# A change to a kernel

A Trainium2 kernel in raw Bass. Each change is traced through the code before it is run; then its result is given, and at the end why.

## The inputs

From the reference program:

~~~python
kernel_name = 'mk_xattn_ffn_d1_seqx_r2_350d89'
~~~

The reference program's inputs, by name, type and shape:

~~~text
x: float32 [16, 224, 512]
ctx_768: float32 [16, 750, 384]
L0_xattn_Wq: float32 [512, 512]
L0_xattn_Wk: float32 [512, 384]
L0_xattn_Wv: float32 [512, 384]
L0_xattn_Wo: float32 [512, 512]
L0_xattn_bo: float32 [512]
L0_ffn_w_gate: float32 [2048, 512]
L0_ffn_w_up: float32 [2048, 512]
L0_ffn_w_down: float32 [512, 2048]
~~~

## The kernel

This version passes the check below.

~~~python
import concourse.bass as bass
from concourse import mybir
from contextlib import ExitStack
fp32 = mybir.dt.float32
fp32r = mybir.dt.float32r
fp16 = mybir.dt.float16
bf16 = mybir.dt.bfloat16
int32 = mybir.dt.int32
int8 = mybir.dt.int8
ALU = mybir.AluOpType
ACT = mybir.ActivationFunctionType
AX = mybir.AxisListType
B, LQ, D = 16, 224, 512
LK, DC = 750, 384
H, HD = 4, 128
FF = 2048
TOK = B * LQ
QT, QR = 2, LQ // 2
KT, KR = 6, LK // 6
KD, KC = D // 128, DC // 128
BANK = 512
CA = 376
ATT_SCALE = float(HD) ** -0.5
LN_EPS = 1e-5
Q_EPS = 1e-5
QMAX = 127.0
ROUND = 1536.0
GUESS = 1597463007.0
NEWTON = 3
PIECE = 1024
PIECES = D * FF // 128 // PIECE
AT_ONCE = 4
HALF = 3 * PIECES // AT_ONCE
PIECE_AFTER = [5, 25, 28, 29]
assert 2 * HALF < B - 1 and AT_ONCE == len(PIECE_AFTER)
ORDER = [("S", 0, 0), ("S", 0, 1), ("V", 0), ("S", 1, 0), ("S", 1, 1), ("V", 1), ("V", 2),
         ("T", 0, 0), ("T", 0, 1), ("S", 2, 0), ("S", 2, 1), ("PV", 0),
         ("T", 1, 0), ("T", 1, 1), ("S", 3, 0), ("S", 3, 1), ("PV", 1),
         ("T", 2, 0), ("T", 2, 1), ("K", 0), ("PV", 2), ("T", 3, 0), ("T", 3, 1), ("K", 1), ("PV", 3),
         ("K", 2), ("XT", 0), ("XT", 1), ("K", 3), ("Q",), ("O", 0), ("O", 1)]
NEXT = ("K", "XT", "Q")
FIRST = [u for u in ORDER if u[0] in NEXT]
LAST = [u for u in ORDER if u[0] not in NEXT]
SPLIT = ("V", "T", "PV", "K", "XT", "Q")
UNITS = len(ORDER)
SPLITS = sum(u[0] in SPLIT for u in ORDER)
SLOTS = 4
VCHAIN = 6
PCHAIN = 4 * NEWTON - 1
assert UNITS % SLOTS == 0
class Units:
    def __init__(self, order, b=None):
        self.order = order
        ahead = order is FIRST
        self.shift = -len(FIRST) % SLOTS if ahead else 0
        self.filled_before = 0 if ahead else b * UNITS + len(FIRST)
        self.split_before = 0 if ahead else b * SPLITS + len(FIRST)
        self.splits = [u for u in order if u[0] in SPLIT]
    def __iter__(self):
        return iter(enumerate(self.order))
    def slot(self, j):
        return (j + self.shift) % SLOTS
    def filled(self, j):
        return self.filled_before + j + 1
    def split(self, unit):
        return self.split_before + self.splits.index(unit) + 1
def head_tile(b, h, q):
    return b * H * QT + h * QT + q + 1
def attention(nc, x, kvT, wqT, wkT, wvT, woT, wffn, ident_d, x1_d, ternary, wmean):
    with ExitStack() as ctx:
        def sb(name, shape, dt=fp32):
            return ctx.enter_context(nc.sbuf_tensor("a_" + name, shape, dt))
        def sem(name):
            return ctx.enter_context(nc.semaphore("a_" + name))
        weights = {"K": (wkT, KC), "Q": (wqT, KD), "V": (wvT, KC), "O": (woT, KD)}
        w_hi = {n: sb(f"w{n}_hi", [128, t, D], fp32r) for n, (_, t) in weights.items()}
        w_lo = {n: sb(f"w{n}_lo", [128, t, D], fp32r) for n, (_, t) in weights.items()}
        ident = sb("ident", [128, 128])
        kv_stage = sb("kv_stage", [128, KC, LK])
        kv_hi = sb("kv_hi", [128, KC, LK], fp32r)
        kv_lo = sb("kv_lo", [128, KC, LK], fp32r)
        k_hi = sb("k_hi", [128, H, LK], fp32r)
        k_lo = sb("k_lo", [128, H, LK], fp32r)
        v_hi = sb("v_hi", [KR, KT, D], fp32r)
        v_lo = sb("v_lo", [KR, KT, D], fp32r)
        xln = sb("xln", [QR, QT, D])
        q_hi = sb("q_hi", [128, H, LQ], fp32r)
        q_lo = sb("q_lo", [128, H, LQ], fp32r)
        probs_all = sb("probs", [128, 2 * QT * LK])
        probs = probs_all[0:QR, :].rearrange("p (a q n) -> p a q n", a=2, q=QT)
        turned = [sb(n, [128, QT * KT * QR], fp32r) for n in ("turned_hi", "turned_lo")]
        pt_flat = [z[0:KR, :].rearrange("p (t n) -> p t n", t=KT) for z in turned]
        pt_hi, pt_lo = (z[0:KR, :].rearrange("p (t q n) -> p t q n", q=QT, t=KT) for z in turned)
        xt_flat = [z[:, 0:QT * KD * QR].rearrange("p (t n) -> p t n", t=KD) for z in turned]
        xt_hi, xt_lo = (z[:, 0:QT * KD * QR].rearrange("p (t q n) -> p t q n", q=QT, t=KD) for z in turned)
        piece = sb("piece", [128, 2, PIECE])
        sums = sb("sums", [128, 3 * PIECES])
        allsums = sb("allsums", [128, 3 * PIECES])
        above_at = sb("above_at", [128, 3 * PIECES])
        below_at = sb("below_at", [128, 3 * PIECES])
        w_stage = [probs_all[:, 0:KD * D].rearrange("p (t n) -> p t n", t=KD),
                   piece[:, :, :].rearrange("p a (t n) -> p (a t) n", n=D)]
        c_hi = sb("c_hi", [128, H, LQ], fp32r)
        c_lo = sb("c_lo", [128, H, LQ], fp32r)
        xres = sb("xres", [QR, QT, D])
        stats = sb("stats", [QR, QT, 6])
        meanvar = sb("meanvar", [QR, QT, 2])
        vare = sb("vare", [QR, QT])
        half = sb("half", [QR, QT])
        rstd = sb("rstd", [QR, QT])
        newt = sb("newt", [QR, QT])
        minus_half_var = sb("minus_half_var", [QR, QT])
        one_half = sb("one_half", [QR, QT])
        negmax = sb("negmax", [QR, H * QT])
        rowsum = sb("rowsum", [QR, H * QT])
        rinv = sb("rinv", [QR, H * QT])
        psum = [ctx.enter_context(nc.psum_tensor(f"a_unit{i}", [128, 2 * BANK], fp32)) for i in range(SLOTS)]
        const_in = sem("const_in")
        piece_in = [sem(f"piece_in{i}") for i in range(2)]
        piece_used = sem("piece_used")
        below_done = sem("below_done")
        allsums_done = sem("allsums_done")
        wchain = sem("wchain")
        w_in = [sem(f"w_in{i}") for i in range(2)]
        w_hi_done = sem("w_hi_done")
        w_lo_done = sem("w_lo_done")
        stage_in = sem("stage_in")
        kv_hi_in = sem("kv_hi_in")
        kv_lo_done = sem("kv_lo_done")
        xln_in = sem("xln_in")
        xres_in = sem("xres_in")
        one_half_set = sem("one_half_set")
        guess_done = sem("guess_done")
        rstd_done = sem("rstd_done")
        xn_done = sem("xn_done")
        units_filled = sem("units_filled")
        hi_done = sem("hi_done")
        lo_done = sem("lo_done")
        max_done = sem("max_done")
        exp_done = sem("exp_done")
        rinv_done = sem("rinv_done")
        probs_done = sem("probs_done")
        x1_done = sem("x1_done")
        x1_stored = sem("x1_stored")
        vchain = sem("vchain")
        pchain = sem("pchain")
        block = ctx.enter_context(nc.Block())
        WIDE = slice(BANK - CA, BANK - CA + LK)
        TR = slice(BANK - 3 * QR, BANK + 3 * QR)
        def over_batches(engine, batch, between=None):
            with engine.Fori(0, HALF) as b:
                batch(b, False, "sum")
            if between:
                between()
            with engine.Fori(HALF, 2 * HALF) as b:
                batch(b, False, "ternary")
            with engine.Fori(2 * HALF, B - 1) as b:
                batch(b, False, None)
            batch(B - 1, True, None)
        @block.sync
        def _(sp):
            sp.sem_inc(x1_stored, 16)
            names = list(weights)
            def load_weight(i):
                src, t = weights[names[i]]
                if i >= 2:
                    sp.wait_ge(w_lo_done, i - 1)
                sp.dma_start(w_stage[i % 2][:, 0:t, :], src.rearrange("(t p) n -> p t n", p=128))\
                  .then_inc(w_in[i % 2], 16)
            def load_stage(b):
                sp.dma_start(kv_stage[:], kvT[bass.ds(b, 1), :, :].rearrange("a (t p) n -> p (a t) n", p=128))\
                  .then_inc(stage_in, 16)
            def load_x(dst, b, signal):
                sp.dma_start(dst[:], x[bass.ds(b * LQ, LQ), :].rearrange("(t p) n -> p t n", p=QR))\
                  .then_inc(signal, 16)
            load_weight(0)
            load_stage(0)
            load_x(xln, 0, xln_in)
            load_weight(1)
            sp.dma_start(ident[:], ident_d).then_inc(const_in, 16)
            load_weight(2)
            load_weight(3)
            sp.wait_ge(w_lo_done, 4)
            def load_piece(b, k, pieces):
                if pieces:
                    sp.wait_ge(piece_used, AT_ONCE * b + k + 1)
                    n = AT_ONCE * (b - (0 if pieces == "sum" else HALF)) + k
                    sp.dma_start(piece[:, k % 2, :], wffn[bass.ds(n, 1), :, :].rearrange("a p n -> p (a n)"))\
                      .then_inc(piece_in[k % 2], 16)
            def batch(b, last, pieces):
                if not last:
                    sp.wait_ge(units_filled, Units(ORDER, b).filled(-1) - QT)
                    load_x(xln, b + 1, xln_in)
                load_piece(b, 0, pieces)
                if not last:
                    sp.wait_ge(kv_lo_done, b + 1)
                    load_stage(b + 1)
                load_piece(b, 1, pieces)
                sp.wait_ge(x1_stored, 16 * b + 16)
                load_x(xres, b, xres_in)
                load_piece(b, 2, pieces)
                load_piece(b, 3, pieces)
                sp.wait_ge(x1_done, QT * b + 2 * QT)
                sp.dma_start(x1_d[bass.ds(b * LQ, LQ), :].rearrange("(t p) n -> p t n", p=QR), xres[:])\
                  .then_inc(x1_stored, 16)
            over_batches(sp, batch)
            sp.wait_ge(x1_stored, 16 * B + 16)
        @block.gpsimd
        def _(pool):
            def load_hi(b):
                pool.dma_start(kv_hi[:], kvT[bass.ds(b, 1), :, :].rearrange("a (t p) n -> p (a t) n", p=128))\
                    .then_inc(kv_hi_in, 16)
            def newton(b):
                pool.wait_ge(guess_done, b + 1)
                for i in range(NEWTON):
                    steps = [lambda: nc.gpsimd.tensor_tensor(newt[:], rstd[:], rstd[:], ALU.mult),
                             lambda: nc.gpsimd.tensor_tensor(newt[:], newt[:], minus_half_var[:], ALU.mult),
                             lambda: nc.gpsimd.tensor_tensor(newt[:], newt[:], one_half[:], ALU.add),
                             lambda: nc.gpsimd.tensor_tensor(rstd[:], rstd[:], newt[:], ALU.mult)]
                    for k, step in enumerate(steps):
                        if 4 * i + k < PCHAIN:
                            step().then_inc(pchain, 1)
                            pool.wait_ge(pchain, PCHAIN * b + 4 * i + k + 1)
                        else:
                            step().then_inc(rstd_done, 1)
            def normalise(b, h, q):
                pool.wait_ge(rinv_done, head_tile(b, h, q))
                i = h * QT + q
                nc.gpsimd.tensor_tensor(probs[:, h % 2, q, :], probs[:, h % 2, q, :],
                                        rinv[:, i:i + 1].to_broadcast([QR, LK]), ALU.mult).then_inc(probs_done, 1)
            load_hi(0)
            nc.gpsimd.memset(one_half[:], 1.5).then_inc(one_half_set, 1)
            pool.wait_ge(one_half_set, 1)
            newton(0)
            def batch(b, last, pieces):
                for h in range(H):
                    for q in range(QT):
                        normalise(b, h, q)
                    if h == 1 and not last:
                        newton(b + 1)
                    if h == 0 and not last:
                        pool.wait_ge(units_filled, Units(ORDER, b).filled(ORDER.index(("V", 2))))
                        load_hi(b + 1)
            def add_sums():
                pool.wait_ge(piece_used, AT_ONCE * HALF + 2)
                nc.gpsimd.partition_all_reduce(allsums[:], sums[:], 128, bass.bass_isa.ReduceOp.add)\
                    .then_inc(allsums_done, 1)
            over_batches(pool, batch, between=add_sums)
        def copied(slot, kind, *a):
            u = psum[slot]
            if kind == "K":
                return u[:, WIDE], k_hi[:, a[0], :], k_lo[:, a[0], :], 1.0
            if kind == "V":
                t = slice(2 * a[0], 2 * a[0] + 2)
                return u[0:KR, :].rearrange("p (t n) -> p t n", t=2), v_hi[:, t, :], v_lo[:, t, :], 1.0
            if kind == "XT":
                return (u[:, 0:KD * QR].rearrange("p (t n) -> p t n", t=KD),
                        xt_hi[:, :, a[0], :], xt_lo[:, :, a[0], :], 1.0)
            if kind == "Q":
                src = u[:, :].rearrange("p (t n) -> p t n", t=2)[:, :, 0:2 * LQ]
                hi, lo = (z[:, :, :].rearrange("p (t h) n -> p t (h n)", t=2) for z in (q_hi, q_lo))
                return src, hi, lo, ATT_SCALE
            if kind == "T":
                return (u[0:KR, TR].rearrange("p (t n) -> p t n", t=KT),
                        pt_hi[:, :, a[1], :], pt_lo[:, :, a[1], :], 1.0)
            return u[:, 0:LQ], c_hi[:, a[0], :], c_lo[:, a[0], :], 1.0
        @block.scalar
        def _(act):
            def split_weight(i):
                n = list(weights)[i]
                act.wait_ge(w_in[i % 2], 16 * (i // 2) + 16)
                nc.scalar.activation(w_hi[n][:], w_stage[i % 2][:, 0:weights[n][1], :], ACT.Copy)\
                    .then_inc(w_hi_done, 1)
            def batch(units, b):
                for j, u in units:
                    if b is None and u == ("XT", 0):
                        split_weight(1)
                    if u[0] == "S":
                        _, h, q = u
                        i = h * QT + q
                        act.wait_ge(max_done, head_tile(b, h, q))
                        nc.scalar.activation(probs[:, h % 2, q, :], psum[units.slot(j)][0:QR, WIDE], ACT.Exp,
                                             bias=negmax[:, i:i + 1], accum_out=rowsum[:, i:i + 1])\
                            .then_inc(exp_done, 1)
                    if u[0] in SPLIT:
                        src, hi, _, factor = copied(units.slot(j), *u)
                        act.wait_ge(units_filled, units.filled(j))
                        nc.scalar.activation(hi, src, ACT.Copy, scale=factor).then_inc(hi_done, 1)
            split_weight(0)
            batch(Units(FIRST), None)
            split_weight(2)
            split_weight(3)
            over_batches(act, lambda b, last, _: batch(Units(LAST if last else ORDER, b), b))
        @block.vector
        def _(dve):
            def split_weight(i):
                n = list(weights)[i]
                dve.wait_ge(w_hi_done, i + 1)
                nc.vector.tensor_tensor(w_lo[n][:], w_stage[i % 2][:, 0:weights[n][1], :],
                                        w_hi[n][:].bitcast(fp32), ALU.subtract).then_inc(w_lo_done, 1)
            def layernorm_stats(b):
                done = [VCHAIN * b]
                def link(*instructions):
                    for ins in instructions:
                        ins.then_inc(vchain, 1)
                        done[0] = done[0] + 1
                    dve.wait_ge(vchain, done[0])
                dve.wait_ge(xln_in, 16 * b + 16)
                for q in range(QT):
                    nc.vector.bn_stats(stats[:, q, :], xln[:, q, :]).then_inc(vchain, 1)
                done[0] = done[0] + QT
                dve.wait_ge(vchain, done[0])
                nc.vector.memset(half[:], 0.0)
                link(*[nc.vector.bn_aggr(meanvar[:, q, :], stats[:, q, :]) for q in range(QT)])
                link(nc.vector.tensor_scalar(vare[:], meanvar[:, :, 1], LN_EPS, None, ALU.add))
                link(nc.vector.tensor_scalar(half[:].bitcast(int32), vare[:].bitcast(int32), 1, None,
                                             ALU.arith_shift_right))
                nc.vector.tensor_scalar(minus_half_var[:], vare[:], -0.5, None, ALU.mult)
                nc.vector.tensor_scalar(rstd[:].bitcast(int32), half[:].bitcast(int32), -1.0, GUESS,
                                        ALU.mult, ALU.add).then_inc(guess_done, 1)
            def split_kv(b):
                dve.wait_ge(kv_hi_in, 16 * b + 16)
                dve.wait_ge(stage_in, 16 * b + 16)
                nc.vector.tensor_tensor(kv_lo[:], kv_stage[:], kv_hi[:].bitcast(fp32), ALU.subtract)\
                    .then_inc(kv_lo_done, 1)
            def use_piece(b, k, pieces):
                n = AT_ONCE * (b - (0 if pieces == "sum" else HALF)) + k
                w = piece[:, k % 2, :]
                dve.wait_ge(piece_in[k % 2], 16 * (AT_ONCE // 2 * b + k // 2) + 16)
                if pieces == "sum":
                    ins = nc.vector.tensor_reduce(sums[:, bass.ds(n, 1)], w, AX.X, ALU.add,
                                                  apply_absolute_value=True)
                else:
                    t = ternary[:, bass.ds(n, 1), :].rearrange("p a n -> p (a n)")
                    nc.vector.tensor_scalar(t, w, below_at[:, bass.ds(n, 1)], None, ALU.is_lt).then_inc(below_done, 1)
                    dve.wait_ge(below_done, n + 1)
                    ins = nc.vector.scalar_tensor_tensor(t, w, above_at[:, bass.ds(n, 1)], t,
                                                         ALU.is_gt, ALU.subtract)
                ins.then_inc(piece_used, 1)
            def weight_means():
                dve.wait_ge(allsums_done, 1)
                nc.vector.tensor_reduce(wmean[:], allsums[:, :].rearrange("p (m t) -> p m t", m=3), AX.X, ALU.add)\
                    .then_inc(wchain, 1)
                dve.wait_ge(wchain, 1)
                nc.vector.tensor_scalar(wmean[:], wmean[:], 1.0 / (D * FF), Q_EPS, ALU.mult, ALU.max)\
                    .then_inc(wchain, 1)
                dve.wait_ge(wchain, 2)
                for m in range(3):
                    at = slice(m * PIECES, (m + 1) * PIECES)
                    mean = wmean[:, m:m + 1].to_broadcast([128, PIECES])
                    nc.vector.tensor_scalar(above_at[:, at], mean, 0.5, None, ALU.mult).then_inc(wchain, 1)
                    nc.vector.tensor_scalar(below_at[:, at], mean, -0.5, None, ALU.mult).then_inc(wchain, 1)
                dve.wait_ge(wchain, 8)
            def layernorm_apply(b):
                dve.wait_ge(rstd_done, b + 1)
                for q in range(QT):
                    nc.vector.tensor_scalar(xln[:, q, :], xln[:, q, :], meanvar[:, q, 0:1], rstd[:, q:q + 1],
                                            ALU.subtract, ALU.mult).then_inc(xn_done, 1)
            def invert_sum(b, h, q):
                i = h * QT + q
                dve.wait_ge(exp_done, head_tile(b, h, q))
                nc.vector.reciprocal(rinv[:, i:i + 1], rowsum[:, i:i + 1]).then_inc(rinv_done, 1)
            def batch(units, b, last=False, pieces=None):
                for j, u in units:
                    slot = units.slot(j)
                    if b is None and u == ("XT", 0):
                        split_weight(1)
                    if u == ("K", 2):
                        layernorm_apply(0 if b is None else b + 1)
                    if u[0] == "S":
                        _, h, q = u
                        i = h * QT + q
                        dve.wait_ge(units_filled, units.filled(j))
                        nc.vector.tensor_reduce(negmax[:, i:i + 1], psum[slot][0:QR, WIDE], AX.X, ALU.max,
                                                negate=True).then_inc(max_done, 1)
                    elif u[0] == "O":
                        q = u[1]
                        dve.wait_ge(units_filled, units.filled(j))
                        if q == 0:
                            dve.wait_ge(xres_in, 16 * b + 16)
                        nc.vector.tensor_tensor(xres[:, q, :], psum[slot][0:QR, 0:D], xres[:, q, :], ALU.add)\
                            .then_inc(x1_done, 1)
                    else:
                        src, hi, lo, factor = copied(slot, *u)
                        dve.wait_ge(hi_done, units.split(u))
                        if factor == 1.0:
                            ins = nc.vector.tensor_tensor(lo, src, hi.bitcast(fp32), ALU.subtract)
                        else:
                            ins = nc.vector.scalar_tensor_tensor(lo, src, factor, hi.bitcast(fp32),
                                                                 ALU.mult, ALU.subtract)
                        ins.then_inc(lo_done, 1)
                    if j >= 2 and units.order[j - 2][0] == "S":
                        invert_sum(b, *units.order[j - 2][1:])
                    if u == ("V", 0) and not last:
                        layernorm_stats(b + 1)
                    if u == ("S", H - 1, QT - 1) and not last:
                        split_kv(b + 1)
                    if pieces and j in PIECE_AFTER:
                        use_piece(b, PIECE_AFTER.index(j), pieces)
            dve.sem_inc(x1_done, QT)
            dve.sem_inc(piece_used, 2)
            layernorm_stats(0)
            split_weight(0)
            split_kv(0)
            batch(Units(FIRST), None)
            split_weight(2)
            split_weight(3)
            over_batches(dve, lambda b, last, pieces: batch(Units(LAST if last else ORDER, b), b, last, pieces),
                         between=weight_means)
        @block.tensor
        def _(pe):
            def product(out, left, right, start, stop):
                pairs = ((left[1], right[0]), (left[0], right[1]), (left[0], right[0]))
                for n, (a, c) in enumerate(pairs):
                    last = nc.tensor.matmul(out, a, c, start=start and n == 0, stop=stop and n == 2)
                return last
            def both(hi, lo, *at):
                return hi[at], lo[at]
            def fill(slot, kind, *a):
                u = psum[slot]
                every = slice(None)
                if kind == "K":
                    head = slice(a[0] * HD, (a[0] + 1) * HD)
                    for lo_col, n in ((0, CA), (CA, LK - CA)):
                        for k in range(KC):
                            last = product(u[:, BANK - CA + lo_col:BANK - CA + lo_col + n],
                                           both(w_hi["K"], w_lo["K"], every, k, head),
                                           both(kv_hi, kv_lo, every, k, slice(lo_col, lo_col + n)),
                                           k == 0, k == KC - 1)
                if kind == "V":
                    for t in range(2):
                        rows = slice((2 * a[0] + t) * KR, (2 * a[0] + t + 1) * KR)
                        for k in range(KC):
                            last = product(u[0:KR, t * BANK:(t + 1) * BANK],
                                           both(kv_hi, kv_lo, every, k, rows),
                                           both(w_hi["V"], w_lo["V"], every, k, every), k == 0, k == KC - 1)
                if kind == "XT":
                    for k in range(KD):
                        last = nc.tensor.transpose(u[:, k * QR:(k + 1) * QR],
                                                   xln[:, a[0], k * 128:(k + 1) * 128], ident[0:QR, 0:QR])
                if kind == "Q":
                    for h in range(H):
                        at = (h // 2) * BANK + (h % 2) * LQ
                        for k in range(KD):
                            last = product(u[:, at:at + LQ],
                                           both(w_hi["Q"], w_lo["Q"], every, k, slice(h * HD, (h + 1) * HD)),
                                           both(*xt_flat, every, k), k == 0, k == KD - 1)
                if kind == "S":
                    h, q = a
                    for lo_col, n in ((0, CA), (CA, LK - CA)):
                        last = product(u[0:QR, BANK - CA + lo_col:BANK - CA + lo_col + n],
                                       both(q_hi, q_lo, every, h, slice(q * QR, (q + 1) * QR)),
                                       both(k_hi, k_lo, every, h, slice(lo_col, lo_col + n)), True, True)
                if kind == "T":
                    h, q = a
                    for t in range(KT):
                        at = TR.start + t * QR
                        last = nc.tensor.transpose(u[0:KR, at:at + QR], probs[:, h % 2, q, t * KR:(t + 1) * KR],
                                                   ident[0:QR, 0:QR])
                if kind == "PV":
                    for t in range(KT):
                        last = product(u[:, 0:LQ],
                                       both(v_hi, v_lo, every, t, slice(a[0] * HD, (a[0] + 1) * HD)),
                                       both(*pt_flat, every, t), t == 0, t == KT - 1)
                if kind == "O":
                    for h in range(H):
                        last = product(u[0:QR, 0:D], both(c_hi, c_lo, every, h, slice(a[0] * QR, (a[0] + 1) * QR)),
                                       both(w_hi["O"], w_lo["O"], every, h, every), h == 0, h == H - 1)
                last.then_inc(units_filled, 1)
            def wait_operands(units, b, j, kind, *a):
                following = 0 if b is None else b + 1
                if kind == "K" and a[0] == 0:
                    pe.wait_ge(kv_lo_done, following + 1)
                if kind == "XT":
                    pe.wait_ge(xn_done, QT * following + a[0] + 1)
                if kind == "Q" and b is None:
                    pe.wait_ge(w_lo_done, 2)
                if kind == "O" and a[0] == 0:
                    pe.wait_ge(w_lo_done, 4)
                if kind == "Q":
                    pe.wait_ge(lo_done, units.split(("XT", QT - 1)))
                if kind == "S" and j == 0:
                    pe.wait_ge(lo_done, units.split_before)
                if kind == "T":
                    pe.wait_ge(probs_done, head_tile(b, *a))
                if kind == "PV":
                    pe.wait_ge(lo_done, units.split(("T", a[0], QT - 1)))
                if kind == "O" and a[0] == 0:
                    pe.wait_ge(lo_done, units.split(("PV", H - 1)))
            def wait_slot(units, b, j):
                if j >= SLOTS:
                    u = units.order[j - SLOTS]
                    if u[0] == "S":
                        pe.wait_ge(exp_done, head_tile(b, *u[1:]))
                    elif u[0] == "O":
                        pe.wait_ge(x1_done, QT * b + u[1] + 1 + QT)
                    else:
                        pe.wait_ge(lo_done, units.split(u))
                elif b is not None and j >= SLOTS - QT:
                    pe.wait_ge(x1_done, QT * b + j - (SLOTS - QT) + 1)
            def batch(units, b):
                for j, u in units:
                    wait_operands(units, b, j, *u)
                    wait_slot(units, b, j)
                    fill(units.slot(j), *u)
            pe.wait_ge(w_lo_done, 1)
            pe.wait_ge(const_in, 16)
            batch(Units(FIRST), None)
            pe.wait_ge(w_lo_done, 3)
            over_batches(pe, lambda b, last, _: batch(Units(LAST if last else ORDER, b), b))
TILES = TOK // 128
CHUNKS = FF // BANK
FT = FF // 128
STATS_LINKS = 4
LINKS = 20
def feed_forward(nc, x1_d, bo, ternary, wmean, ident16_d, out):
    with ExitStack() as ctx:
        def sb(name, shape, dt=fp32):
            return ctx.enter_context(nc.sbuf_tensor("f_" + name, shape, dt))
        def sem(name):
            return ctx.enter_context(nc.semaphore("f_" + name))
        def ps(name, shape, dt=fp32):
            return ctx.enter_context(nc.psum_tensor("f_" + name, shape, dt))
        w = [sb(n, [128, PIECES, PIECE], bf16) for n in ("gate", "up", "down_w")]
        gate, up, down_w = (z[:, :, :] for z in w)
        wg, wu = (z.rearrange("p (t c) n -> p t (c n)", t=KD) for z in (gate, up))
        wd = down_w.rearrange("p t (c n) -> p (t c) n", n=D)
        bias = sb("bias", [128, D])
        gate2up = sb("gate2up", [128, 1])
        down_q = sb("down_q", [128, 1])
        ident = sb("ident", [128, 128], fp16)
        xl = sb("xl", [128, D])
        xr = sb("xr", [128, D])
        stats = sb("stats", [128, 6])
        mv = sb("mv", [128, 2])
        vare, half, rstd, newt = (sb(n, [128, 1]) for n in ("vare", "half", "rstd", "newt"))
        minus_half_var = sb("minus_half_var", [128, 1])
        one_half = sb("one_half", [128, 1])
        xmax, xclip, xrec, xscale, xstep, xcube = (sb(n, [128, 1]) for n in
                                                  ("xmax", "xclip", "xrec", "xscale", "xstep", "xcube"))
        hfac = sb("hfac", [128, 1])
        hmax3 = sb("hmax3", [128, CHUNKS - 1])
        hbound = sb("hbound", [128, 2])
        hclip, hrec, hscale = (sb(n, [128, 1]) for n in ("hclip", "hrec", "hscale"))
        ystep = sb("ystep", [128, 1])
        xq = sb("xq", [128, D], fp16)
        xqT = sb("xqT", [128, KD, 128], bf16)
        r = sb("r", [128, CHUNKS, BANK])
        h = sb("h", [128, FF])
        hq = sb("hq", [128, FF], fp16)
        hqT = sb("hqT", [128, FT, 128], bf16)
        gu = [ps(f"gu{i}", [128, 2, BANK]) for i in range(2)]
        hT = [ps(f"hT{i}", [128, FT // 2, 128], fp16) for i in range(2)]
        down = ps("down", [128, D])
        xT = ps("xT", [128, KD, 128], fp16)
        const_in = sem("const_in")
        wchain = sem("wchain")
        w_ready = [sem(f"w_ready{m}") for m in range(3)]
        xl_in = sem("xl_in")
        xl_biased = sem("xl_biased")
        xr_biased = sem("xr_biased")
        xr_in = sem("xr_in")
        one_half_set = sem("one_half_set")
        guess_done = sem("guess_done")
        rstd_done = sem("rstd_done")
        pchain = sem("pchain")
        vchain = sem("vchain")
        xq_done = sem("xq_done")
        xT_filled = sem("xT_filled")
        xqT_done = sem("xqT_done")
        gate_filled = sem("gate_filled")
        up_filled = sem("up_filled")
        relu_done = sem("relu_done")
        square_done = sem("square_done")
        h_done = sem("h_done")
        hscale_done = sem("hscale_done")
        hq_done = sem("hq_done")
        hT_filled = sem("hT_filled")
        hqT_done = sem("hqT_done")
        down_filled = sem("down_filled")
        y_done = sem("y_done")
        y_stored = sem("y_stored")
        block = ctx.enter_context(nc.Block())
        def over_tiles(engine, step):
            step(0, True, 2)
            with engine.Fori(1, TILES - 2) as i:
                step(i, False, 2)
            step(TILES - 2, False, 1)
            step(TILES - 1, False, 0)
        @block.sync
        def _(sp):
            def load_xl(i):
                sp.dma_start(xl[:], x1_d[bass.ds(i * 128, 128), :]).then_inc(xl_in, 16)
            def load_xr(i):
                sp.wait_ge(y_stored, 16 * i + 16)
                sp.dma_start(xr[:], x1_d[bass.ds(i * 128, 128), :]).then_inc(xr_in, 16)
            def store(i):
                sp.wait_ge(y_done, i + 2)
                sp.dma_start(out[bass.ds(i * 128, 128), :], xr[:]).then_inc(y_stored, 16)
            sp.sem_inc(y_stored, 16)
            load_xl(0)
            sp.dma_start(bias[:], bo.to_broadcast([128, D])).then_inc(const_in, 16)
            sp.dma_start(ident[:], ident16_d).then_inc(const_in, 16)
            sp.wait_ge(xq_done, 1)
            load_xl(1)
            def step(i, first, left):
                if not first:
                    load_xr(i - 1)
                if left == 2:
                    sp.wait_ge(xq_done, i + 2)
                    load_xl(i + 2)
                if not first:
                    store(i - 1)
            over_tiles(sp, step)
            load_xr(TILES - 1)
            store(TILES - 1)
            sp.wait_ge(y_stored, 16 * TILES + 16)
        @block.gpsimd
        def _(pool):
            nc.gpsimd.memset(one_half[:], 1.5).then_inc(one_half_set, 1)
            pool.wait_ge(one_half_set, 1)
            def newton(i):
                pool.wait_ge(guess_done, i + 1)
                for n in range(NEWTON):
                    steps = [lambda: nc.gpsimd.tensor_tensor(newt[:], rstd[:], rstd[:], ALU.mult),
                             lambda: nc.gpsimd.tensor_tensor(newt[:], newt[:], minus_half_var[:], ALU.mult),
                             lambda: nc.gpsimd.tensor_tensor(newt[:], newt[:], one_half[:], ALU.add),
                             lambda: nc.gpsimd.tensor_tensor(rstd[:], rstd[:], newt[:], ALU.mult)]
                    for k, s in enumerate(steps):
                        if 4 * n + k < PCHAIN:
                            s().then_inc(pchain, 1)
                            pool.wait_ge(pchain, PCHAIN * i + 4 * n + k + 1)
                        else:
                            s().then_inc(rstd_done, 1)
            def add_bias(x1, arrived, signal, i):
                pool.wait_ge(arrived, 16 * i + 16)
                nc.gpsimd.tensor_tensor(x1[:], x1[:], bias[:], ALU.add).then_inc(signal, 1)
            pool.wait_ge(const_in, 32)
            add_bias(xl, xl_in, xl_biased, 0)
            newton(0)
            add_bias(xl, xl_in, xl_biased, 1)
            def step(i, first, left):
                if left:
                    newton(i + 1)
                if not first:
                    add_bias(xr, xr_in, xr_biased, i - 1)
                if left == 2:
                    add_bias(xl, xl_in, xl_biased, i + 2)
            over_tiles(pool, step)
            add_bias(xr, xr_in, xr_biased, TILES - 1)
        @block.scalar
        def _(act):
            def copy_xT(i):
                act.wait_ge(xT_filled, i + 1)
                nc.scalar.activation(xqT[:], xT[:], ACT.Copy, bias=-ROUND).then_inc(xqT_done, 1)
            def copy_hT(i):
                for n in range(2):
                    act.wait_ge(hT_filled, 2 * i + n + 1)
                    nc.scalar.activation(hqT[:, n * FT // 2:(n + 1) * FT // 2, :], hT[n][:], ACT.Copy, bias=-ROUND)\
                        .then_inc(hqT_done, 1)
            def convert(m):
                nc.scalar.activation(w[m][:], ternary[:, m * PIECES:(m + 1) * PIECES, :], ACT.Copy)\
                    .then_inc(w_ready[m], 1)
            def quantise_h(i, c):
                if c == 0:
                    act.wait_ge(hscale_done, i + 1)
                chunk = slice(c * BANK, (c + 1) * BANK)
                nc.scalar.activation(hq[:, chunk], h[:, chunk], ACT.Copy, bias=ROUND, scale=hscale[:])\
                    .then_inc(hq_done, 1)
            convert(1)
            copy_xT(0)
            def step(i, first, left):
                for c in range(CHUNKS):
                    if c == CHUNKS - 1 and not first:
                        copy_hT(i - 1)
                    if c == 2 and not first:
                        for late in range(2, CHUNKS):
                            quantise_h(i - 1, late)
                    act.wait_ge(gate_filled, CHUNKS * i + c + 1)
                    if not first:
                        act.wait_ge(h_done, CHUNKS * (i - 1) + c + 1)
                    nc.scalar.activation(r[:, c, :], gu[c % 2][:, 0, :], ACT.Relu).then_inc(relu_done, 1)
                    if c < 2 and not first:
                        quantise_h(i - 1, c)
                    act.wait_ge(relu_done, CHUNKS * i + c + 1)
                    nc.scalar.activation(r[:, c, :], r[:, c, :], ACT.Square).then_inc(square_done, 1)
                if left:
                    copy_xT(i + 1)
            over_tiles(act, step)
            for c in range(CHUNKS):
                quantise_h(TILES - 1, c)
            copy_hT(TILES - 1)
        @block.vector
        def _(dve):
            done = [0]
            def link(ins, sem_=wchain):
                ins.then_inc(sem_, 1)
                done[0] = done[0] + 1
                dve.wait_ge(sem_, done[0])
            def mark(ins):
                ins.then_inc(vchain, 1)
                done[0] = done[0] + 1
            def layernorm_stats(i):
                dve.wait_ge(xl_biased, i + 1)
                nc.vector.bn_stats(stats[:], xl[:]).then_inc(vchain, 1)
                done[0] = done[0] + 1
                dve.wait_ge(vchain, done[0])
                nc.vector.memset(half[:], 0.0)
                link(nc.vector.bn_aggr(mv[:], stats[:]), vchain)
                link(nc.vector.tensor_scalar(vare[:], mv[:, 1:2], LN_EPS, None, ALU.add), vchain)
                link(nc.vector.tensor_scalar(half[:].bitcast(int32), vare[:].bitcast(int32), 1, None,
                                             ALU.arith_shift_right), vchain)
                nc.vector.tensor_scalar(minus_half_var[:], vare[:], -0.5, None, ALU.mult)
                nc.vector.tensor_scalar(rstd[:].bitcast(int32), half[:].bitcast(int32), -1.0, GUESS,
                                        ALU.mult, ALU.add).then_inc(guess_done, 1)
            def quantise_x(i, odd):
                dve.wait_ge(rstd_done, i + 1)
                link(nc.vector.tensor_scalar(xl[:], xl[:], mv[:, 0:1], rstd[:], ALU.subtract, ALU.mult), vchain)
                link(nc.vector.tensor_reduce(xmax[:], xl[:], AX.X, ALU.max, apply_absolute_value=True), vchain)
                link(nc.vector.tensor_scalar(xclip[:], xmax[:], Q_EPS, None, ALU.max), vchain)
                mark(nc.vector.tensor_scalar(xstep[:], xclip[:], 1.0 / QMAX, None, ALU.mult))
                link(nc.vector.reciprocal(xrec[:], xclip[:]), vchain)
                mark(nc.vector.tensor_scalar(xcube[:], xstep[:], xstep[:], xstep[:], ALU.mult, ALU.mult))
                link(nc.vector.tensor_scalar(xscale[:], xrec[:], QMAX, None, ALU.mult), vchain)
                nc.vector.tensor_scalar(xq[:], xl[:], xscale[:], ROUND, ALU.mult, ALU.add).then_inc(xq_done, 1)
            link(nc.vector.tensor_scalar(gate2up[:], wmean[:, 0:1], wmean[:, 0:1], wmean[:, 1:2], ALU.mult, ALU.mult))
            link(nc.vector.tensor_scalar(down_q[:], wmean[:, 2:3], 1.0 / QMAX, None, ALU.mult))
            done[0] = 0
            nc.vector.tensor_copy(w[0][:], ternary[:, 0:PIECES, :]).then_inc(w_ready[0], 1)
            layernorm_stats(0)
            quantise_x(0, 0)
            nc.vector.tensor_copy(w[2][:], ternary[:, 2 * PIECES:, :]).then_inc(w_ready[2], 1)
            layernorm_stats(1)
            ahead = done[0]
            dve.sem_inc(y_done, 1)
            def output_step(i):
                dve.wait_ge(y_done, i + 1)
                mark(nc.vector.tensor_scalar(ystep[:], hclip[:], down_q[:], None, ALU.mult))
            def residual(i):
                dve.wait_ge(down_filled, i + 1)
                dve.wait_ge(xr_biased, i + 1)
                nc.vector.scalar_tensor_tensor(xr[:], down[:], ystep[:], xr[:], ALU.mult, ALU.add)\
                    .then_inc(y_done, 1)
            def step(i, first, left):
                done[0] = ahead + (0 if first else (i - 1) * LINKS + FIRST_LINKS[0])
                if left == 0:
                    done[0] -= STATS_LINKS
                start = done[0]
                for c in range(CHUNKS):
                    if c == 1:
                        if not first:
                            output_step(i - 1)
                        mark(nc.vector.tensor_scalar(hfac[:], xcube[:], gate2up[:], None, ALU.mult))
                    if c == 2 and left:
                        quantise_x(i + 1, None)
                    dve.wait_ge(square_done, CHUNKS * i + c + 1)
                    dve.wait_ge(up_filled, CHUNKS * i + c + 1)
                    nc.vector.tensor_tensor(h[:, c * BANK:(c + 1) * BANK], gu[c % 2][:, 1, :], r[:, c, :],
                                            ALU.mult).then_inc(h_done, 1)
                    if c == 3:
                        dve.wait_ge(vchain, done[0])
                        mark(nc.vector.tensor_scalar(hbound[:, 1:2], hmax3[:, 1:2], hfac[:], hbound[:, 0:1],
                                                     ALU.mult, ALU.max))
                    if c >= 1:
                        dve.wait_ge(h_done, CHUNKS * i + c + 1)
                        part = h[:, (c if c > 1 else 0) * BANK:(c + 1) * BANK]
                        ins = nc.vector.tensor_reduce(hmax3[:, c - 1:c], part, AX.X, ALU.max,
                                                      apply_absolute_value=True)
                    if c == 1:
                        link(ins, vchain)
                        mark(nc.vector.tensor_scalar(hbound[:, 0:1], hmax3[:, 0:1], hfac[:], Q_EPS, ALU.mult, ALU.max))
                    elif c == 2:
                        mark(ins)
                    elif c == 3:
                        link(ins, vchain)
                link(nc.vector.tensor_scalar(hclip[:], hmax3[:, 2:3], hfac[:], hbound[:, 1:2], ALU.mult, ALU.max), vchain)
                link(nc.vector.reciprocal(hrec[:], hclip[:]), vchain)
                nc.vector.tensor_scalar(hscale[:], hrec[:], hfac[:], QMAX, ALU.mult, ALU.mult)\
                    .then_inc(hscale_done, 1)
                if not first:
                    residual(i - 1)
                if left == 2:
                    layernorm_stats(i + 2)
                return done[0] - start
            FIRST_LINKS = [0]
            FIRST_LINKS[0] = step(0, True, 2)
            assert FIRST_LINKS[0] + 1 == LINKS, FIRST_LINKS
            with dve.Fori(1, TILES - 2) as i:
                step(i, False, 2)
            step(TILES - 2, False, 1)
            step(TILES - 1, False, 0)
            output_step(TILES - 1)
            dve.wait_ge(vchain, done[0])
            residual(TILES - 1)
        @block.tensor
        def _(pe):
            def transpose_x(i):
                pe.wait_ge(xq_done, i + 1)
                for k in range(KD):
                    last = nc.tensor.transpose(xT[:, k, :], xq[:, k * 128:(k + 1) * 128], ident[:])
                last.then_inc(xT_filled, 1)
            def transpose_h(i):
                for n in range(2):
                    pe.wait_ge(hq_done, CHUNKS * i + (n + 1) * CHUNKS // 2)
                    for t in range(FT // 2):
                        at = (n * FT // 2 + t) * 128
                        last = nc.tensor.transpose(hT[n][:, t, :], hq[:, at:at + 128], ident[:])
                    last.then_inc(hT_filled, 1)
            def down_half(i, n):
                pe.wait_ge(hqT_done, 2 * i + n + 1)
                if n == 0:
                    pe.wait_ge(y_done, i + 1)
                for t in range(n * FT // 2, (n + 1) * FT // 2):
                    last = nc.tensor.matmul(down[:], hqT[:, t, :], wd[:, t, :], start=t == 0, stop=t == FT - 1)
                if n == 1:
                    last.then_inc(down_filled, 1)
            pe.wait_ge(const_in, 32)
            transpose_x(0)
            for m in range(3):
                pe.wait_ge(w_ready[m], 1)
            def step(i, first, left):
                pe.wait_ge(xqT_done, i + 1)
                for c in range(CHUNKS):
                    if c == CHUNKS - 1 and not first:
                        transpose_h(i - 1)
                    for n, (side, used, filled) in enumerate(((wg, relu_done, gate_filled),
                                                              (wu, h_done, up_filled))):
                        if not first or c >= 2:
                            pe.wait_ge(used, CHUNKS * i + c - 1)
                        for k in range(KD):
                            ins = nc.tensor.matmul(gu[c % 2][:, n, :], xqT[:, k, :],
                                                   side[:, k, c * BANK:(c + 1) * BANK],
                                                   start=k == 0, stop=k == KD - 1)
                        ins.then_inc(filled, 1)
                if not first:
                    down_half(i - 1, 0)
                if left:
                    transpose_x(i + 1)
                if not first:
                    down_half(i - 1, 1)
            over_tiles(pe, step)
            transpose_h(TILES - 1)
            down_half(TILES - 1, 0)
            down_half(TILES - 1, 1)
def kernel(x, ctx_768, L0_xattn_Wq, L0_xattn_Wk, L0_xattn_Wv, L0_xattn_Wo, L0_xattn_bo,
           L0_ffn_w_gate, L0_ffn_w_up, L0_ffn_w_down):
    import numpy as np
    import concourse.bacc as bacc
    from concourse.bass_utils import run_bass_kernel_spmd
    def pieces(a):
        a = np.asarray(a).T
        a = a.reshape(a.shape[0] // 128, 128, a.shape[1]).transpose(1, 0, 2)
        return a.reshape(128, PIECES, PIECE).transpose(1, 0, 2)
    def turned(a):
        return np.ascontiguousarray(np.asarray(a).T)
    nc = bacc.Bacc("TRN2", target_bir_lowering=False, num_devices=1)
    arrays = {
        "in_x": np.ascontiguousarray(np.asarray(x)).reshape(TOK, D),
        "in_kvT": np.ascontiguousarray(np.transpose(np.asarray(ctx_768), (0, 2, 1))),
        "in_wqT": turned(L0_xattn_Wq), "in_wkT": turned(L0_xattn_Wk),
        "in_wvT": turned(L0_xattn_Wv), "in_woT": turned(L0_xattn_Wo),
        "in_bo": np.ascontiguousarray(np.asarray(L0_xattn_bo)).reshape(1, D),
        "in_wffn": np.concatenate([pieces(w) for w in (L0_ffn_w_gate, L0_ffn_w_up, L0_ffn_w_down)]),
        "in_ident": np.eye(128, dtype=np.float32), "in_ident16": np.eye(128, dtype=np.float16),
    }
    t = {n: nc.dram_tensor(n, a.shape, mybir.dt.from_np(a.dtype), kind="ExternalInput").ap()
         for n, a in arrays.items()}
    x1 = nc.dram_tensor("x1", (TOK, D), fp32, kind="Internal").ap()
    out = nc.dram_tensor("out_y", (TOK, D), fp32, kind="ExternalOutput").ap()
    with ExitStack() as ctx:
        ternary = ctx.enter_context(nc.sbuf_tensor("ternary", [128, 3 * PIECES, PIECE], int8))
        wmean = ctx.enter_context(nc.sbuf_tensor("wmean", [128, 3], fp32))
        attention(nc, t["in_x"], t["in_kvT"], t["in_wqT"], t["in_wkT"], t["in_wvT"], t["in_woT"], t["in_wffn"],
                  t["in_ident"], x1, ternary, wmean)
        feed_forward(nc, x1, t["in_bo"], ternary, wmean, t["in_ident16"], out)
    r = run_bass_kernel_spmd(nc, [arrays], core_ids=[0])
    return r.results[0]["out_y"].reshape(B, LQ, D)
~~~

## The check

Each version is built for the chip and then run in the instruction-level simulator with its race detector on. The run must end, and the outputs must be finite and agree with the reference within bounds. A version can fail by a data race, a semaphore race, a deadlock, NaN or inf, wrong values, a read of memory that it has not written, or a refusal by the build. The simulator fills memory that was never written with NaN and refuses most reads of bytes that still belong to an earlier tile.

## Change 1, to the kernel above

~~~diff
--- before.py
+++ after.py
@@ -31,10 +31,10 @@
 PIECES = D * FF // 128 // PIECE
 AT_ONCE = 4
 HALF = 3 * PIECES // AT_ONCE
-PIECE_AFTER = [5, 25, 28, 29]
+PIECE_AFTER = [1, 4, 28, 28]
 assert 2 * HALF < B - 1 and AT_ONCE == len(PIECE_AFTER)
-ORDER = [("S", 0, 0), ("S", 0, 1), ("V", 0), ("S", 1, 0), ("S", 1, 1), ("V", 1), ("V", 2),
-         ("T", 0, 0), ("T", 0, 1), ("S", 2, 0), ("S", 2, 1), ("PV", 0),
+ORDER = [("S", 0, 0), ("S", 0, 1), ("V", 0), ("S", 1, 0), ("S", 1, 1), ("V", 1),
+         ("T", 0, 0), ("T", 0, 1), ("V", 2), ("S", 2, 0), ("S", 2, 1), ("PV", 0),
          ("T", 1, 0), ("T", 1, 1), ("S", 3, 0), ("S", 3, 1), ("PV", 1),
          ("T", 2, 0), ("T", 2, 1), ("K", 0), ("PV", 2), ("T", 3, 0), ("T", 3, 1), ("K", 1), ("PV", 3),
          ("K", 2), ("XT", 0), ("XT", 1), ("K", 3), ("Q",), ("O", 0), ("O", 1)]
@@ -236,7 +236,7 @@
                 for h in range(H):
                     for q in range(QT):
                         normalise(b, h, q)
-                    if h == 1 and not last:
+                    if h == H - 1 and not last:
                         newton(b + 1)
                     if h == 0 and not last:
                         pool.wait_ge(units_filled, Units(ORDER, b).filled(ORDER.index(("V", 2))))
@@ -367,6 +367,9 @@
                         split_weight(1)
                     if u == ("K", 2):
                         layernorm_apply(0 if b is None else b + 1)
+                    if j and u[0] != "S" and units.order[j - 1][0] == "S":
+                        for q in range(QT):
+                            invert_sum(b, units.order[j - 1][1], q)
                     if u[0] == "S":
                         _, h, q = u
                         i = h * QT + q
@@ -389,14 +392,13 @@
                             ins = nc.vector.scalar_tensor_tensor(lo, src, factor, hi.bitcast(fp32),
                                                                  ALU.mult, ALU.subtract)
                         ins.then_inc(lo_done, 1)
-                    if j >= 2 and units.order[j - 2][0] == "S":
-                        invert_sum(b, *units.order[j - 2][1:])
                     if u == ("V", 0) and not last:
                         layernorm_stats(b + 1)
                     if u == ("S", H - 1, QT - 1) and not last:
                         split_kv(b + 1)
-                    if pieces and j in PIECE_AFTER:
-                        use_piece(b, PIECE_AFTER.index(j), pieces)
+                    for k in range(AT_ONCE):
+                        if pieces and j == PIECE_AFTER[k]:
+                            use_piece(b, k, pieces)
             dve.sem_inc(x1_done, QT)
             dve.sem_inc(piece_used, 2)
             layernorm_stats(0)
@@ -416,7 +418,7 @@
                 return last
             def both(hi, lo, *at):
                 return hi[at], lo[at]
-            def fill(slot, kind, *a):
+            def fill(slot, v2_split, kind, *a):
                 u = psum[slot]
                 every = slice(None)
                 if kind == "K":
@@ -459,6 +461,8 @@
                                                    ident[0:QR, 0:QR])
                 if kind == "PV":
                     for t in range(KT):
+                        if a[0] == 0 and t == 4:
+                            pe.wait_ge(lo_done, v2_split)
                         last = product(u[:, 0:LQ],
                                        both(v_hi, v_lo, every, t, slice(a[0] * HD, (a[0] + 1) * HD)),
                                        both(*pt_flat, every, t), t == 0, t == KT - 1)
@@ -502,7 +506,7 @@
                 for j, u in units:
                     wait_operands(units, b, j, *u)
                     wait_slot(units, b, j)
-                    fill(units.slot(j), *u)
+                    fill(units.slot(j), None if b is None else units.split(("V", 2)), *u)
             pe.wait_ge(w_lo_done, 1)
             pe.wait_ge(const_in, 16)
             batch(Units(FIRST), None)
~~~

### Trace

1. The hunks, in order.
 - `PIECE_AFTER = [1, 4, 28, 28]`: changes when DVE consumes `piece`, and so `piece_in`, `piece_used`, `sums`, `ternary`.
 - `ORDER`: `("V", 2)` moves from index 6 to 8, and `T 0 0`, `T 0 1` move to 6 and 7. This touches PSUM slots, split numbers and fill numbers.
 - Pool: `newton(b + 1)` moves behind head 3. It touches `rstd`, `newt`, `pchain`, `rstd_done`.
 - DVE: `invert_sum` now runs for both `q` at the head of the first non-S unit after an S. It touches `rowsum`, `rinv`, `exp_done`, `rinv_done`.
 - DVE: the old delayed `invert_sum` is removed, and a loop over `k` replaces the `index` lookup.
 - PE: `fill` gains `v2_split`, PV of head 0 waits on `lo_done` at `t == 4`, and the call passes the value.

2. The new index table is: 0 S00, 1 S01, 2 V0, 3 S10, 4 S11, 5 V1, 6 T00, 7 T01, 8 V2, 9 S20, 10 S21, 11 PV0, 12 T10, 13 T11, 14 S30, 15 S31, 16 PV1, 17 T20, 18 T21, 19 K0, 20 PV2, 21 T30, 22 T31, 23 K1, 24 PV3, 25 K2, 26 XT0, 27 XT1, 28 K3, 29 Q, 30 O0, 31 O1. `UNITS` stays 32. Splits within a batch are V0=1, V1=2, T00=3, T01=4, V2=5, PV0=6. `LAST` agrees up to index 18, so V2 is also split 5 there.

3. Does PE reuse a PSUM slot too early? `wait_slot` derives its wait from `units.order[j - SLOTS]`. T00 (slot 2) waits for V0's lo. T01 (slot 3) waits for S10's exp, V2 (slot 0) for S11's exp, S20 (slot 1) for V1's lo, S21 (slot 2) for T00's lo, PV0 (slot 3) for T01's lo, T10 (slot 0) for V2's lo. Each is the last reader: exp follows the max through `max_done`, and lo follows hi through `hi_done`. Every slot has two banks of its own, so the reads of V2 in slot 0 do not meet PV0 in slot 3.

4. Does PV0 read `v_hi`/`v_lo` before they exist? `wait_operands` for PV0 waits for split `("T", 0, 1)`, which is now only 4. That covers V0, V1, T00 and T01, so tiles 0..3 and all of `pt_flat`. Tiles 4 and 5 come from V2, whose slice is `slice(2 * a[0], 2 * a[0] + 2)` with `a[0]=2`. The added `pe.wait_ge(lo_done, v2_split)` at `t == 4` asks for 5, exactly V2. DVE waits on `hi_done` before the lo, so ACT's `v_hi` is covered too. PV1 onwards comes after that wait on the same queue. The read is closed.

5. Can that mid-group wait deadlock? V2 was filled at index 8; ACT copies it after T01 and DVE subtracts it before unit 9. DVE's earlier waits are on units 0..8 only. None needs PV0, so lo 5 arrives. No other matmul enters slot 3 between, so the accumulation group is undisturbed. `FIRST` has no PV, so `None` is never used; `fill(slot, v2_split, kind, *a)` matches the call.

6. Does each head's `invert_sum` still run exactly once per `q`, in order? S pairs end at 1, 4, 10 and 15; the next units are V0 (2), V1 (5), PV0 (11), PV1 (16). Each gets `q` = 0 and 1 with `units.order[j - 1][1]` as the head, giving `rinv_done` 8b+1 to 8b+8 in head order. In `FIRST` no S exists, and in `LAST` PV1 remains at 16.

7. Does DVE block on exp there? At unit 2 it waits for `exp_done` 8b+2. ACT does S00 and S01 before V0, needing only maxima issued at DVE units 0 and 1. At unit 11 it needs S21's exp, which ACT does at unit 10. At 16 the same holds for S31. T00 then needs `probs_done` 8b+1, which pool gives after `rinv_done` 8b+1 from unit 2. No cycle appears.

8. Is `probs` overwritten early? Head 2 shares the buffer of head 0. Exp of S20 follows `max_done`, which follows `units_filled` of unit 9, past T00 and T01 at 6 and 7. The Trainium skill states that matmuls complete in program order, so the transposes have read. Head 3 (14, 15) is past T1 (12, 13); next batch's head 0 is past T2. `turned` is rewritten for T00 only after fill 6, past the previous Q; T10's copy follows fill 12, past PV0.

9. `rowsum` and `rinv` columns are reused only a batch later, after rinv, normalise, T and fill have chained them. Both are safe with the earlier reciprocal.

10. Pool's `load_hi(b + 1)` waits for `filled(ORDER.index(("V", 2)))`, now fill 9 of the batch. V2 is still the last reader of batch b's `kv_hi`, K being for the next batch. Pool has finished head 0 by then, and V2 needs nothing later from pool; T10, which needs head 1, is index 12. DVE's `split_kv(b + 1)` after unit 15 sits past V2's reads of `kv_lo`.

11. Does the later `newton(b + 1)` stall something? Its guess comes from `layernorm_stats(b + 1)` after V0. It follows normalise of (3,1), whose rinv is issued at DVE unit 16. `layernorm_apply` waits at K2, unit 25, and PE needs XT only at 26. T31's `probs_done` comes before newton. The next rewrite of `rstd` and `minus_half_var` is at unit 2 of the next batch, after DVE waited on `rstd_done`. The chain counts per `b` are the same.

12. Pieces: sp loads piece k when real uses reach 4b+k-1, because of the initial 2. Use 0 at unit 1 needs load 0, which waits for piece 2 of the previous batch and for the xln load after the previous Q. Use 1 at unit 4 needs load 1, preceded by `kv_lo_done` b+1, already given. Loads 2 and 3 wait for uses 0 and 1 (units 1 and 4) and for `x1_stored` of the previous batch, which DVE's O units fed. Unit 28 then takes k=2 and k=3 in sequence, from halves 0 and 1. The sp wait on this batch's `x1_done` comes after all four loads, so there is no cycle.

13. Would `index` have lost the duplicate 28? The new loop visits k=2 and k=3 separately, so 4 increments per batch persist. `HALF` is 3·8/4 = 6, so `piece_used` reaches 26 after six batches, matching `AT_ONCE * HALF + 2`. Ternary use at unit 1 of batch 6 follows `weight_means`, which waits `wchain` 8. `below_done` follows n = 0..23 in order.

14. Weighing: no shape or allocation changes. The riskiest access is PV0's read of `v_hi`/`v_lo` tiles 4 and 5, now behind the T wait; `pe.wait_ge(lo_done, v2_split)` closes it. The forecast is a pass.

Verdict before the run: it passes the check (chance of passing: 93 in 100).

### Result

The version passed the check.

## Why change 1 passed

A near version failed with a data race:

~~~text
RaceCondition: Single-core race (core 0)
READ(a_v_hi) without proper synchronization with prior op WRITE(a_v_hi) which is Activation instruction #20, but this READ is only synchronized with Activation instructions through #19.
Prior Instruction I-713 : ACT Activation wait:S[a_units_filled]>=R[Activation_tmp_710] out=[dt.float32r@a_v_hi_set+2048:[[3072, 125], [1, 1024]]] in=[dt.float32@a_unit0_set:[[1024, 125], [1, 1024]], 0, 1, 0] func=ActivationFunctionType.Copy  update:S[a_hi_done]++1
[cut]
~~~

From that version to this one:

~~~diff
--- before.py
+++ after.py
@@ -419,5 +419,5 @@
             def both(hi, lo, *at):
                 return hi[at], lo[at]
-            def fill(slot, kind, *a):
+            def fill(slot, v2_split, kind, *a):
                 u = psum[slot]
                 every = slice(None)
@@ -462,4 +462,6 @@
                 if kind == "PV":
                     for t in range(KT):
+                        if a[0] == 0 and t == 4:
+                            pe.wait_ge(lo_done, v2_split)
                         last = product(u[:, 0:LQ],
                                        both(v_hi, v_lo, every, t, slice(a[0] * HD, (a[0] + 1) * HD)),
@@ -505,5 +507,5 @@
                     wait_operands(units, b, j, *u)
                     wait_slot(units, b, j)
-                    fill(units.slot(j), *u)
+                    fill(units.slot(j), None if b is None else units.split(("V", 2)), *u)
             pe.wait_ge(w_lo_done, 1)
             pe.wait_ge(const_in, 16)
~~~

The tightest place is PV of head 0 reading `v_hi`/`v_lo` tiles 4 and 5. In the first kernel `("V", 2)` was split 3 and `("T", 0, 1)` split 5, so PV0's `lo_done` wait for that T also covered V2. In the new `ORDER`, T01 is split 4 and V2 split 5, so the same wait leaves V2 outside. The line `pe.wait_ge(lo_done, v2_split)`, run for `a[0] == 0 and t == 4`, restores the order. DVE waits on `hi_done` before its subtract, so that one count covers both ACT's `v_hi` and DVE's `v_lo`. Products for t = 0 to 3 use only V0 and V1.

The near version lacks the wait. Its message names the write `a_v_hi_set+2048`: 4 × 512 elements, hence tile 4 onward, from `a_unit0_set`, the slot of V2 at index 8. A read was synchronised only through Activation #19, while the write is #20. The reading instruction is cut from the message; it is likely a PV0 matmul. The three hunks create, pass and apply that wait.

The deciding rule comes from the code and the message: a semaphore wait does not order producers that only a later count includes.

On a chip. No chip run of this version is shown, and a pass in the simulator leaves that open.

The trace in hindsight. The forecast was right; step 4 decided it, with split 4 for T01 against split 5 for V2 and tiles 4 and 5 as the exposed bytes. Step 12 has one false generalisation: "the xln load after the previous Q". The threshold is 32b + 7 - 2 = 32b + 5. For b ≥ 1 that is the previous Q, but for b = 0 it is 5, the fill of XT1 in `FIRST`, with K3 and Q still to come. The piece argument survives, since that fill needs no piece; the `xln` load is safe there too, since XT1 is the last reader of `xln`. Step 5's "DVE's earlier waits are on units 0..8 only" leaves out `xln_in` after V0 and `piece_in` at units 1 and 4, neither of which needs PV0. The pass agrees with steps 5, 7 and 12 that no deadlock arises in the simulator.

To carry over. When a change reorders units tracked by one cumulative semaphore, recompute the split number behind each existing wait and check every operand the wait used to cover incidentally, tile by tile.
